# A change to a kernel

A Trainium2 kernel in Tile for eight cores. Each change is traced through the code before it is run; then its result is given, and at the end why.

## The reference

~~~python
import numpy as np
import jax
import jax.numpy as jnp
def _softmax(x, axis=-1):
    return jax.nn.softmax(x, axis=axis)
def _gelu(x):
    return jax.nn.gelu(x, approximate=True)
def _silu(x):
    return jax.nn.silu(x)
def _sigmoid(x):
    return jax.nn.sigmoid(x)
def _layernorm(x, axis=-1, eps=1e-05):
    m = jnp.mean(x, axis=axis, keepdims=True)
    v = jnp.var(x, axis=axis, keepdims=True)
    return (x - m) / jnp.sqrt(v + eps)
def _scatter_add(tgt, idx, src, axis=0):
    return tgt.at[idx].add(src)
def _segment_sum(src, seg, n):
    return jax.ops.segment_sum(src, seg, n)
kernel_name = 'mk_cond_seq_d1_seqx_r4_a1ac83'
def setup_float32(seed: int=0):
    np.random.seed(seed)
    _w = jnp.asarray
    def _rec_inputs():
        import jax
        import jax.numpy as jnp
        _rk = jax.random.key(0)
        x = -0.0002928 + 1 * jax.random.normal(jax.random.fold_in(_rk, 1), (8, 512, 256), jnp.float32)
        _lenS = 512 - jax.random.randint(jax.random.fold_in(_rk, 7), (8,), 0, max(1, 512 // 4) + 1, jnp.int32)
        _lenS2 = 512 - jax.random.randint(jax.random.fold_in(_rk, 8), (8,), 0, max(1, 512 // 4) + 1, jnp.int32)
        cond_1024 = 0.000887014 + 1.03683 * jax.random.normal(jax.random.fold_in(_rk, 11), (8, 256), jnp.float32)
        return (x, cond_1024)
    x, cond_1024 = _rec_inputs()
    def _L0_cond_setup():
        import math
        import jax, jax.numpy as jnp
        import numpy as np
        D_MODEL = 256
        N_HEADS = 16
        FFN_DIM = 1024
        EPS = 1e-05
        def _layernorm(x, w, b):
            mu = jnp.mean(x, axis=-1, keepdims=True)
            var = jnp.var(x, axis=-1, keepdims=True)
            return (x - mu) * jax.lax.rsqrt(var + EPS) * w + b
        def _modulate(x, shift, scale):
            return x * (1.0 + scale[:, None, :]) + shift[:, None, :]
        key = jax.random.key(0)
        ks = jax.random.split(key, 16)
        B, S, D, F = (2, 512, D_MODEL, FFN_DIM)
        s = 0.02
        return {'x': jax.random.normal(ks[0], (B, S, D), jnp.float32), 't_emb': jax.random.normal(ks[1], (B, D), jnp.float32), 'ln1_w': jnp.ones((D,), jnp.float32), 'ln1_b': jnp.zeros((D,), jnp.float32), 'ln2_w': jnp.ones((D,), jnp.float32), 'ln2_b': jnp.zeros((D,), jnp.float32), 'wq': jax.random.normal(ks[2], (D, D), jnp.float32) * s, 'bq': jnp.zeros((D,), jnp.float32), 'wk': jax.random.normal(ks[3], (D, D), jnp.float32) * s, 'bk': jnp.zeros((D,), jnp.float32), 'wv': jax.random.normal(ks[4], (D, D), jnp.float32) * s, 'bv': jnp.zeros((D,), jnp.float32), 'wo': jax.random.normal(ks[5], (D, D), jnp.float32) * s, 'bo': jnp.zeros((D,), jnp.float32), 'wt_attn': jax.random.normal(ks[6], (D, 2 * D), jnp.float32) * s, 'bt_attn': jnp.zeros((2 * D,), jnp.float32), 'wt_ffn': jax.random.normal(ks[7], (D, 2 * D), jnp.float32) * s, 'bt_ffn': jnp.zeros((2 * D,), jnp.float32), 'w1': jax.random.normal(ks[8], (D, F), jnp.float32) * s, 'b1': jnp.zeros((F,), jnp.float32), 'w2': jax.random.normal(ks[9], (F, D), jnp.float32) * s, 'b2': jnp.zeros((D,), jnp.float32)}
    _L0_cond_all = _L0_cond_setup()
    _L0_cond_in = {k: v for k, v in _L0_cond_all.items() if k in ('ln1_w', 'ln1_b', 'ln2_w', 'ln2_b', 'wq', 'bq', 'wk', 'bk', 'wv', 'bv', 'wo', 'bo', 'wt_attn', 'bt_attn', 'wt_ffn', 'bt_ffn', 'w1', 'b1', 'w2', 'b2')}
    del _L0_cond_all
    return {'x': x, 'cond_1024': cond_1024, 'L0_cond_ln1_w': _L0_cond_in['ln1_w'], 'L0_cond_ln1_b': _L0_cond_in['ln1_b'], 'L0_cond_ln2_w': _L0_cond_in['ln2_w'], 'L0_cond_ln2_b': _L0_cond_in['ln2_b'], 'L0_cond_wq': _L0_cond_in['wq'], 'L0_cond_bq': _L0_cond_in['bq'], 'L0_cond_wk': _L0_cond_in['wk'], 'L0_cond_bk': _L0_cond_in['bk'], 'L0_cond_wv': _L0_cond_in['wv'], 'L0_cond_bv': _L0_cond_in['bv'], 'L0_cond_wo': _L0_cond_in['wo'], 'L0_cond_bo': _L0_cond_in['bo'], 'L0_cond_wt_attn': _L0_cond_in['wt_attn'], 'L0_cond_bt_attn': _L0_cond_in['bt_attn'], 'L0_cond_wt_ffn': _L0_cond_in['wt_ffn'], 'L0_cond_bt_ffn': _L0_cond_in['bt_ffn'], 'L0_cond_w1': _L0_cond_in['w1'], 'L0_cond_b1': _L0_cond_in['b1'], 'L0_cond_w2': _L0_cond_in['w2'], 'L0_cond_b2': _L0_cond_in['b2']}
def reference_float32(x, cond_1024, L0_cond_ln1_w, L0_cond_ln1_b, L0_cond_ln2_w, L0_cond_ln2_b, L0_cond_wq, L0_cond_bq, L0_cond_wk, L0_cond_bk, L0_cond_wv, L0_cond_bv, L0_cond_wo, L0_cond_bo, L0_cond_wt_attn, L0_cond_bt_attn, L0_cond_wt_ffn, L0_cond_bt_ffn, L0_cond_w1, L0_cond_b1, L0_cond_w2, L0_cond_b2):
    import jax
    import jax.numpy as jnp
    def _L0_cond_ref(x, t_emb, ln1_w, ln1_b, ln2_w, ln2_b, wq, bq, wk, bk, wv, bv, wo, bo, wt_attn, bt_attn, wt_ffn, bt_ffn, w1, b1, w2, b2):
        import math
        import jax, jax.numpy as jnp
        import numpy as np
        D_MODEL = 256
        N_HEADS = 16
        FFN_DIM = 1024
        EPS = 1e-05
        def _layernorm(x, w, b):
            mu = jnp.mean(x, axis=-1, keepdims=True)
            var = jnp.var(x, axis=-1, keepdims=True)
            return (x - mu) * jax.lax.rsqrt(var + EPS) * w + b
        def _modulate(x, shift, scale):
            return x * (1.0 + scale[:, None, :]) + shift[:, None, :]
        B, S, D = x.shape
        H = N_HEADS
        hd = D // H
        residual = x
        xn = _layernorm(x, ln1_w, ln1_b)
        t_attn = t_emb @ wt_attn + bt_attn
        shift_a, scale_a = jnp.split(t_attn, 2, axis=-1)
        xn = _modulate(xn, shift_a, scale_a)
        q = (xn @ wq + bq).reshape(B, S, H, hd).transpose(0, 2, 1, 3)
        k = (xn @ wk + bk).reshape(B, S, H, hd).transpose(0, 2, 1, 3)
        v = (xn @ wv + bv).reshape(B, S, H, hd).transpose(0, 2, 1, 3)
        scores = jnp.einsum('bhqd,bhkd->bhqk', q, k) / math.sqrt(hd)
        attn = jax.nn.softmax(scores, axis=-1)
        out = jnp.einsum('bhqk,bhkd->bhqd', attn, v)
        out = out.transpose(0, 2, 1, 3).reshape(B, S, D)
        x = residual + (out @ wo + bo)
        residual = x
        xn = _layernorm(x, ln2_w, ln2_b)
        t_ffn = t_emb @ wt_ffn + bt_ffn
        shift_f, scale_f = jnp.split(t_ffn, 2, axis=-1)
        xn = _modulate(xn, shift_f, scale_f)
        h = jax.nn.gelu(xn @ w1 + b1, approximate=False)
        x = residual + (h @ w2 + b2)
        return x
    x = _L0_cond_ref(x, cond_1024, L0_cond_ln1_w, L0_cond_ln1_b, L0_cond_ln2_w, L0_cond_ln2_b, L0_cond_wq, L0_cond_bq, L0_cond_wk, L0_cond_bk, L0_cond_wv, L0_cond_bv, L0_cond_wo, L0_cond_bo, L0_cond_wt_attn, L0_cond_bt_attn, L0_cond_wt_ffn, L0_cond_bt_ffn, L0_cond_w1, L0_cond_b1, L0_cond_w2, L0_cond_b2)
    return x
_drawn_inputs = setup_float32
def setup_float32(seed=0):
    import zlib
    import numpy as np
    out = dict(_drawn_inputs(seed))
    spreads = {'L0_cond_ln1_w': (1.0, 0.6),
     'L0_cond_ln1_b': (0.0, 0.727),
     'L0_cond_ln2_w': (1.0, 0.6),
     'L0_cond_ln2_b': (0.0, 0.728),
     'L0_cond_bq': (0.0, 0.8),
     'L0_cond_bk': (0.0, 0.8),
     'L0_cond_bv': (0.0, 0.271),
     'L0_cond_bo': (0.0, 0.1),
     'L0_cond_bt_attn': (0.0, 0.75),
     'L0_cond_bt_ffn': (0.0, 0.483),
     'L0_cond_b1': (0.0, 0.1),
     'L0_cond_b2': (0.0, 0.1)}
    factors = {'L0_cond_wq': 8.0, 'L0_cond_wk': 8.0}
    for name, (base, spread) in spreads.items():
        noise = np.random.default_rng([zlib.crc32(name.encode()), seed]).standard_normal(out[name].shape)
        drawn = base * np.exp(spread * noise) if base else spread * noise
        out[name] = jnp.asarray(drawn.astype(out[name].dtype))
    for name, factor in factors.items():
        out[name] = (out[name] * factor).astype(out[name].dtype)
    return out
def setup_inputs():
    return {k: jnp.asarray(v).astype(jnp.bfloat16) for k, v in setup_float32(0).items()}
def reference(**inputs):
    out = reference_float32(**{k: v.astype(jnp.float32) for k, v in inputs.items()})
    return jax.tree.map(lambda v: v.astype(jnp.bfloat16), out)
~~~

## The kernel

This version passes the check below.

~~~python
import numpy as np
from contextlib import ExitStack
from concourse import bass, mybir, masks
from concourse.libnrt import PhysicalAddress, logical_to_physical_core_id
from concourse.kernels.custom_comms.operand import get_peer_info
DT = mybir.dt
BF = DT.bfloat16
F32 = DT.float32
AF = mybir.ActivationFunctionType
OP = mybir.AluOpType
AX = mybir.AxisListType
ET = mybir.EngineType
P = "L0_cond_"
EPS = 1e-5
def input_shard_spec():
    return {
        "x": (("core_a", "core_b", "hbm"), None, None),
        "cond_1024": (("core_a", "core_b", "hbm"), None),
    }
def chip_cores(arm):
    base = arm.logical - arm.logical % 8
    return arm.logical % 8, [
        PhysicalAddress.from_phys(logical_to_physical_core_id(base + r, arm.node_id_4), node_id=arm.node_id_4)
        for r in range(8)
    ]
def kernel(tc, ins, outs):
    nc = tc.nc
    out = outs[0]
    W = {k[len(P):]: v for k, v in ins.items() if k.startswith(P)}
    with ExitStack() as es:
        const = es.enter_context(tc.sbuf_pool(name="const", bufs=1))
        work = es.enter_context(tc.sbuf_pool(name="work", bufs=2))
        ppool = es.enter_context(tc.sbuf_pool(name="ppool", bufs=14))
        pS = es.enter_context(tc.psum_pool(name="pS", bufs=2))
        pE = es.enter_context(tc.psum_pool(name="pE", bufs=3))
        pO = es.enter_context(tc.psum_pool(name="pO", bufs=1))
        es.enter_context(tc.manual_schedule())
        every = const.tile([128, 8, 4, 256], BF, name="every")
        def row(ap, n):
            return ap[:].rearrange("(a b) -> a b", b=n)
        def wide(nm, c, d):
            t = const.tile([128, c, d], BF, name="w_" + nm)
            return t, W[nm][:, :].rearrange("(c p) d -> p c d", p=128)
        x = const.tile([128, 4, 256], BF, name="x")
        crows = const.tile([2, 128], BF, name="crows")
        rows = const.tile([8, 128], BF, name="rows")
        rows2 = const.tile([18, 128], BF, name="rows2")
        qkrows = const.tile([8, 128], BF, name="qkrows")
        brow = const.tile([1, 256], BF, name="brow")
        b2b = const.tile([128, 256], BF, name="b2b")
        rowoff = {}
        for base, lst in ((2, (("ln1_w", 2), ("ln1_b", 2), ("bt_attn", 4))),
                          (10, (("ln2_w", 2), ("ln2_b", 2), ("bt_ffn", 4), ("b1", 8), ("bv", 2)))):
            for nm, k in lst:
                rowoff[nm] = (base, k)
                base += k
        def load_row(eng, nm):
            o, k = rowoff[nm]
            t, o = (rows, o - 2) if o < 10 else (rows2, o - 10)
            eng.dma_start(out=t[o:o + k, :], in_=row(W[nm], 128))
        def load_qk(eng, i, nm):
            eng.dma_start(
                out=qkrows[4 * i:4 * i + 4, :].rearrange("g (j e) -> g j e", e=32)[:, :, 1:17],
                in_=W[nm][:].rearrange("(g j e) -> g j e", g=4, e=16))
        wta, wta_d = wide("wt_attn", 2, 512)
        w_q, wq_d = wide("wq", 2, 256)
        w_k, wk_d = wide("wk", 2, 256)
        wv, wv_d = wide("wv", 2, 256)
        wo, wo_d = wide("wo", 2, 256)
        wtf, wtf_d = wide("wt_ffn", 2, 512)
        w1, w1_d = wide("w1", 2, 1024)
        w2, w2_d = wide("w2", 8, 256)
        dummy = const.tile([128, 512], BF, name="dummy")
        nc.vector.memset(dummy[:], 0.0)
        nc.vector.memset(qkrows[:], 0.0)
        epsc = const.tile([128, 1], F32, name="epsc")
        nc.vector.memset(epsc[:], EPS)
        nhalf = const.tile([128, 1], F32, name="nhalf")
        nc.vector.memset(nhalf[:], -0.5)
        xsrc = ins["x"][0, :, :].rearrange("(p t) d -> p t d", t=4)
        nc.sync.dma_start(out=x[:, 0:2, :], in_=xsrc[:, 0:2, :])
        nc.scalar.dma_start(out=x[:, 2:4, :], in_=xsrc[:, 2:4, :])
        ident = const.tile([128, 128], BF, name="ident")
        masks.make_identity(nc, ident[:])
        nc.gpsimd.dma_start(out=w_k[:], in_=wk_d)
        nc.sync.dma_start(out=crows[:], in_=ins["cond_1024"][0, :].rearrange("(a b) -> a b", b=128))
        nc.scalar.dma_start(out=wta[:], in_=wta_d)
        load_row(nc.sync, "bt_attn")
        load_row(nc.sync, "ln1_w")
        load_row(nc.sync, "ln1_b")
        nc.gpsimd.dma_start(out=w_q[:], in_=wq_d)
        nc.scalar.preload_act_table_set("natural_log_exp_and_others")
        load_qk(nc.gpsimd, 1, "bk")
        load_qk(nc.gpsimd, 0, "bq")
        kadd = const.tile([128, 4], F32, name="kadd")
        nc.gpsimd.memset(kadd[:], 0.0)
        for j in range(4):
            nc.gpsimd.memset(kadd[32 * j:32 * j + 1, :], 1.0)
        wqp = const.tile([128, 2, 16, 32], BF, name="wqp")
        wkp = const.tile([128, 2, 16, 32], BF, name="wkp")
        nc.vector.memset(wkp[:], 0.0)
        nc.vector.memset(wqp[:], 0.0)
        ones = const.tile([1, 128], BF, name="ones")
        nc.vector.memset(ones[:], 1.0)
        for c in range(2):
            nc.gpsimd.tensor_copy(wkp[:, c, :, 1:17], w_k[:, c, :].rearrange("p (h e) -> p h e", e=16))
        for c in range(2):
            nc.gpsimd.tensor_copy(wqp[:, c, :, 1:17], w_q[:, c, :].rearrange("p (h e) -> p h e", e=16))
        nms = []
        for i in range(4):
            t = const.tile([128, 4, 32], BF, name=f"nm{i}")
            nc.gpsimd.memset(t[:], 0.0)
            nms.append(t)
        vaug = const.tile([128, 4, 16, 17], BF, name="vaug")
        nc.gpsimd.memset(vaug[:, :, :, 16:17], 1.0)
        cc = es.enter_context(tc.collective(replica_groups=[list(range(8))], shared_outs=[every[:]], sems=6))
        nc.sync.dma_start(out=wv[:], in_=wv_d)
        for nm in ("bt_ffn", "ln2_w", "ln2_b", "bv", "b1"):
            load_row(nc.sync, nm)
        nc.sync.dma_start(out=wtf[:], in_=wtf_d)
        nc.sync.dma_start(out=wo[:], in_=wo_d)
        nc.sync.dma_start(out=brow[:], in_=row(W["bo"], 256))
        nc.sync.dma_start(out=w1[:], in_=w1_d)
        nc.sync.dma_start(out=w2[:], in_=w2_d)
        nc.sync.dma_start(out=b2b[:], in_=W["b2"][:].partition_broadcast(128))
        vec = const.tile([128, 28], F32, name="vec")
        vecb = const.tile([128, 28], BF, name="vecb")
        qkb = const.tile([128, 8], F32, name="qkb")
        def col(nm):
            o, k = rowoff[nm]
            return vec[:, o:o + k]
        def modvec_pe(wt, nm, ps=None):
            if ps is None:
                ps = pE.tile([128, 4], F32, name="ps_t" + nm, tag="E")
            for j in range(4):
                for c in range(2):
                    nc.tensor.matmul(ps[:, j:j + 1], wt[:, c, j * 128:(j + 1) * 128], vecb[:, c:c + 1], start=(c == 0), stop=(c == 1))
            return ps
        def modvec_dve(ps, btname, wname, bname, nm, between=lambda: None):
            u = const.tile([128, 4], F32, name="u" + nm)
            nc.vector.tensor_add(u[:], ps[:, 0:4], col(btname))
            between()
            A = const.tile([128, 2], F32, name="A" + nm)
            B = const.tile([128, 2], F32, name="B" + nm)
            nc.vector.scalar_tensor_tensor(A[:], u[:, 2:4], 1.0, col(wname), op0=OP.add, op1=OP.mult)
            nc.vector.scalar_tensor_tensor(B[:], u[:, 2:4], 1.0, col(bname), op0=OP.add, op1=OP.mult)
            nc.vector.tensor_add(B[:], B[:], u[:, 0:2])
            return A, B
        OM = pO.tile([128, 512], F32, name="OM")
        def warm_s(n):
            ps = pS.tile([128, 2, 512], F32, name="S", tag="S")
            for _ in range(n):
                nc.tensor.matmul(ps[:, 0, :], dummy[:, 0:128], dummy[:], start=True, stop=True)
        def warm(n):
            for _ in range(n):
                S = pS.tile([128, 2, 512], F32, name="S", tag="S")
                nc.tensor.matmul(S[:, 0, :], dummy[:, 0:128], dummy[:], start=True, stop=True)
        z = const.tile([128, 4, 256], BF, name="z")
        st = const.tile([128, 4, 6], F32, name="st1")
        mv = const.tile([128, 4, 2], F32, name="mv1")
        rs = const.tile([128, 4], F32, name="rs1")
        for t in range(4):
            nc.vector.bn_stats(st[:, t, :], x[:, t, :])
        for t in range(4):
            nc.vector.bn_aggr(mv[:, t, :], st[:, t, :])
        warm(8)
        ps_c = pE.tile([128, 2], BF, name="ps_c", tag="E")
        nc.tensor.transpose(ps_c[:], crows[:, :], ident[0:2, 0:2])
        nc.scalar.copy(vecb[:, 0:2], ps_c[:])
        nc.scalar.activation(rs[:], mv[:, :, 1], AF.Ln, bias=epsc[:, 0:1])
        nc.scalar.activation(rs[:], rs[:], AF.Exp, scale=-0.5)
        ps1 = modvec_pe(wta, "1")
        warm(2)
        ps_r = pE.tile([128, 8], BF, name="ps_r", tag="E")
        nc.tensor.transpose(ps_r[:], rows[:, :], ident[0:8, 0:8])
        def zt(t):
            nc.vector.tensor_scalar(z[:, t, :], x[:, t, :], mv[:, t, 0:1], rs[:, t:t + 1], op0=OP.subtract, op1=OP.mult)
        zt(0)
        zt(1)
        nc.vector.tensor_copy(vec[:, 2:10], ps_r[:])
        zt(2)
        A1, B1 = modvec_dve(ps1, "bt_attn", "ln1_w", "ln1_b", "1", lambda: zt(3))
        ps_q = pS.tile([128, 8], BF, name="ps_q", tag="S")
        nc.tensor.transpose(ps_q[:], qkrows[:, :], ident[0:8, 0:8])
        nc.scalar.copy(qkb[:], ps_q[:])
        xnT = const.tile([128, 2, 512], BF, name="xnT")
        zT = [pE.tile([128, 512], BF, name=f"zT{c}", tag="E") for c in range(2)]
        for t in range(4):
            for c in range(2):
                nc.tensor.transpose(zT[c][:, t * 128:(t + 1) * 128], z[:, t, c * 128:(c + 1) * 128], ident[:])
        nc.vector.tensor_scalar(xnT[:, 0, :], zT[0][:], A1[:, 0:1], B1[:, 0:1], op0=OP.mult, op1=OP.add)
        nc.scalar.activation(xnT[:, 1, :], zT[1][:], AF.Identity, bias=B1[:, 1:2], scale=A1[:, 1:2])
        nc.gpsimd.tensor_add(qkb[:, 4:8], qkb[:, 4:8], kadd[:])
        warm(3)
        qT = [const.tile([128, 512], BF, name=f"qT{i}") for i in range(4)]
        kT = [const.tile([128, 512], BF, name=f"kT{i}") for i in range(4)]
        def proj(which, hg, eng, t0=0, t1=4):
            wp, lst, off = (wqp, qT, 0) if which == "q" else (wkp, kT, 4)
            ts_ = slice(t0 * 128, t1 * 128)
            ps = pE.tile([128, 512], F32, name="ps_qk", tag="E")
            for c in range(2):
                nc.tensor.matmul(ps[:, ts_], wp[:, c, 4 * hg:4 * hg + 4, :].rearrange("p h e -> p (h e)"), xnT[:, c, ts_], start=(c == 0), stop=(c == 1))
            bias = qkb[:, off + hg:off + hg + 1]
            if eng == "a":
                nc.scalar.activation(lst[hg][:, ts_], ps[:, ts_], AF.Identity, bias=bias)
            else:
                nc.vector.tensor_scalar_add(lst[hg][:, ts_], ps[:, ts_], bias)
        def vproj(half):
            ps = pE.tile([128, 2, 256], F32, name="ps_v", tag="E")
            for i in range(2):
                kt = 2 * half + i
                for c in range(2):
                    nc.tensor.matmul(ps[:, i, :], xnT[:, c, kt * 128:(kt + 1) * 128], wv[:, c, :], start=(c == 0), stop=(c == 1))
            nc.scalar.copy(vaug[:, 2 * half:2 * half + 2, :, 0:16], ps[:].rearrange("p k (h e) -> p k h e", e=16))
        proj("q", 0, "v", 0, 1)
        proj("k", 0, "a", 0, 2)
        proj("k", 0, "v", 2, 4)
        proj("q", 1, "v", 0, 1)
        proj("k", 1, "a")
        xb = const.tile([128, 4, 256], F32, name="xb")
        L = {}
        def late1():
            ps = OM[:, 0:9].bitcast(BF)
            nc.tensor.transpose(ps, rows2[:, :], ident[0:18, 0:18])
            nc.scalar.copy(vecb[:, 10:28], ps)
            nc.scalar.copy(vec[:, 10:28], ps)
        def late2():
            modvec_pe(wtf, "2", OM[:, 0:4])
        def late3():
            L["AB2"] = modvec_dve(OM[:, 0:4], "bt_ffn", "ln2_w", "ln2_b", "2")
        def late4():
            ps = OM[:, 0:256]
            o = rowoff["bv"][0]
            for c in range(2):
                nc.tensor.matmul(ps, vecb[:, o + c:o + c + 1].to_broadcast([128, 128]), wo[:, c, :], start=(c == 0), stop=False)
            nc.tensor.matmul(ps, ones[:, :], brow[:, :], start=False, stop=True)
            bob = const.tile([128, 256], F32, name="bob")
            nc.scalar.copy(bob[:], ps)
            for t in range(4):
                nc.gpsimd.tensor_add(xb[:, t, :], bob[:], x[:, t, :])
        x1 = const.tile([128, 4, 256], F32, name="x1")
        x1b = const.tile([128, 4, 256], F32, name="x1b")
        x2T = const.tile([128, 2, 512], BF, name="x2T")
        hT = const.tile([128, 8, 512], BF, name="hT")
        y = const.tile([128, 4, 256], BF, name="y")
        O = OM[:, 0:272].rearrange("p (h e) -> p h e", e=17)
        mT = OM[:, 272:400]
        Pb, Q2 = {}, {}
        flip = {}
        def pair(p):
            u = p // 2
            return u // 4, u % 4, 2 * ((p % 2) ^ flip[u])
        def s_pe(p):
            qt, hg, j0 = pair(p)
            S = pS.tile([128, 2, 512], F32, name="S", tag="S")
            for i in range(2):
                r = slice(32 * (j0 + i), 32 * (j0 + i) + 17)
                nc.tensor.matmul(S[:, i, :], qT[hg][r, qt * 128:(qt + 1) * 128], kT[hg][r, :], start=True, stop=True)
            return S
        def s_max(p, S):
            qt, hg, j0 = pair(p)
            nc.vector.tensor_reduce(nms[hg][:, j0:j0 + 2, 0], S[:], axis=AX.X, op=OP.max, negate=True)
        def shift(u, act=True):
            qt, hg = u // 4, u % 4
            nc.tensor.matmul(mT, nms[hg][:].rearrange("p j e -> p (j e)"), ident[:], start=True, stop=False)
            nc.tensor.matmul(mT, ident[:], qT[hg][:, qt * 128:(qt + 1) * 128], start=False, stop=True)
            q2 = work.tile([128, 128], BF, name="q2", bufs=4)
            (nc.scalar.copy if act else nc.vector.tensor_copy)(q2[:], mT)
            Q2[u] = q2
        Et = {}
        def scoresT_pe(p, wide=False):
            qt, hg, j0 = pair(p)
            if wide:
                ps = pS.tile([128, 2, 4, 128], F32, name="Ew", tag="S")
                Et[p] = ps, [ps[:, i] for i in range(2)]
            else:
                Et[p] = None, [pE.tile([128, 4, 128], F32, name="E", tag="E")[:] for i in range(2)]
            for kt in range(4):
                for i in range(2):
                    r = slice(32 * (j0 + i), 32 * (j0 + i) + 17)
                    nc.tensor.matmul(Et[p][1][i][:, kt, :], kT[hg][r, kt * 128:(kt + 1) * 128], Q2[p // 2][r, :], start=True, stop=True)
        def scoresT_act(p):
            j0 = pair(p)[2]
            both, each = Et[p]
            if both is not None:
                Pt = work.tile([128, 2, 4, 128], BF, name="Pw", bufs=3)
                nc.scalar.activation(Pt[:], both[:], AF.Exp, scale=0.25)
                Pb[(p // 2, j0)], Pb[(p // 2, j0 + 1)] = Pt[:, 0], Pt[:, 1]
                return
            for i in range(2):
                Pt = ppool.tile([128, 4, 128], BF, name="Pt")
                nc.scalar.activation(Pt[:], each[i], AF.Exp, scale=0.25)
                Pb[(p // 2, j0 + i)] = Pt[:]
        def scoresT(p):
            scoresT_pe(p)
            scoresT_act(p)
        def av(u, js=range(4)):
            hg = u % 4
            for j in js:
                Pt = Pb[(u, j)]
                h = 4 * hg + j
                for kt in range(4):
                    nc.tensor.matmul(O[:, h, :], Pt[:, kt, :], vaug[:, kt, h, :], start=(kt == 0), stop=(kt == 3))
        on = const.tile([128, 4, 16, 16], BF, name="on")
        oT = const.tile([128, 4, 2, 128], BF, name="oT")
        z2 = const.tile([128, 4, 256], BF, name="z2")
        st2 = const.tile([128, 4, 6], F32, name="st2")
        mv2 = const.tile([128, 4, 2], F32, name="mv2")
        rs2 = const.tile([128, 4], F32, name="rs2")
        def norm(t, h0=0, h1=16):
            rec = work.tile([128, h1 - h0], F32, name=f"rec{h1 - h0}")
            nc.vector.reciprocal(rec[:], O[:, h0:h1, 16])
            nc.vector.tensor_mul(on[:, t, h0:h1], O[:, h0:h1, 0:16], rec[:].unsqueeze(2).to_broadcast([128, h1 - h0, 16]))
        def oT_pe(ps, t0, t1):
            for t in range(t0, t1):
                o = on[:, t].rearrange("p h e -> p (h e)")
                for c in range(2):
                    nc.tensor.transpose(ps[:, t - t0, c, :], o[:, c * 128:(c + 1) * 128], ident[:])
        def oT_out(ps, t0, t1, act=False):
            if act:
                nc.scalar.copy(oT[:, t0:t1], ps)
            else:
                nc.vector.tensor_copy(oT[:, t0:t1], ps)
        def wo_pe(ps, t0, t1):
            for t in range(t0, t1):
                for c in range(2):
                    nc.tensor.matmul(ps[:, t - t0, :], oT[:, t, c, :], wo[:, c, :], start=(c == 0), stop=(c == 1))
        def wo_out(ps, t0, t1):
            nc.vector.tensor_add(x1[:, t0:t1, :], ps, xb[:, t0:t1, :])
            for t in range(t0, t1):
                nc.vector.bn_stats(st2[:, t, :], x1[:, t, :])
            for t in range(t0, t1):
                nc.vector.bn_aggr(mv2[:, t, :], st2[:, t, :])
        def addb2(t0, t1):
            nc.gpsimd.tensor_add(x1b[:, t0:t1, :], x1[:, t0:t1, :], b2b[:].unsqueeze(1).to_broadcast([128, t1 - t0, 256]))
        def rstd_pool(t, eng=None):
            (eng or nc.vector).tensor_scalar_add(rs2[:, t:t + 1], mv2[:, t, 1:2], EPS)
            nc.gpsimd.tensor_tensor(rs2[:, t:t + 1], rs2[:, t:t + 1], nhalf[:], op=OP.pow)
        def z2_out(t, eng):
            eng.tensor_scalar(z2[:, t, :], x1[:, t, :], mv2[:, t, 0:1], rs2[:, t:t + 1], op0=OP.subtract, op1=OP.mult)
        def post(t):
            rstd_pool(t, nc.gpsimd)
            z2_out(t, nc.gpsimd)
            addb2(t, t + 1)
        def z2T_pe(ps, t0, t1):
            for c in range(2):
                for t in range(t0, t1):
                    nc.tensor.transpose(ps[:, c, t - t0, :], z2[:, t, c * 128:(c + 1) * 128], ident[:])
        def z2T_out(ps, t0, t1):
            A2, B2 = L["AB2"]
            for c in range(2):
                nc.vector.tensor_scalar(x2T[:, c, t0 * 128:t1 * 128], ps[:, c].rearrange("p t q -> p (t q)"),
                                        A2[:, c:c + 1], B2[:, c:c + 1], op0=OP.mult, op1=OP.add)
        def w1_pe(ps, f, t0, t1, start=True, stop=True):
            for c in range(2):
                nc.tensor.matmul(ps, w1[:, c, f * 128:(f + 1) * 128], x2T[:, c, t0 * 128:t1 * 128], start=start and c == 0, stop=stop and c == 1)
        def gelu(ps, f, t0, t1):
            o = rowoff["b1"][0] + f
            nc.scalar.activation(hT[:, f, t0 * 128:t1 * 128], ps, AF.Gelu, bias=vec[:, o:o + 1])
        def w2_pe(ps, f, t, start, stop):
            nc.tensor.matmul(ps, hT[:, f, t * 128:(t + 1) * 128], w2[:, f, :], start=start, stop=stop)
        outv = out[:, :, :].rearrange("r (p t) d -> p r t d", t=4)
        def ship(i, t0, t1):
            for arm in tc.SwitchCoreId([ET.Pool, ET.SP], n=128):
                rank, pas = chip_cores(arm)
                masks_ = [None] + [get_peer_info(pas[r], pas[0]).peer_dma_mask for r in range(1, 8)]
                far = [r > 0 and bin(masks_[r]).count("1") < 16 for r in range(8)]
                if rank == 0:
                    if i == 0:
                        cc.wait_entry_barrier(synchronizes=[])
                    nc.sync.dma_start(out=outv[:, 0, t0:t1, :], in_=y[:, t0:t1, :])
                    for k in range(2):
                        rs_ = [r for r in range(1, 8) if far[r] == bool(k)]
                        inc = sum(bin(masks_[r]).count("1") for r in rs_)
                        if not rs_:
                            continue
                        runs = [[rs_[0], rs_[0] + 1]]
                        for r in rs_[1:]:
                            if r == runs[-1][1]:
                                runs[-1][1] += 1
                            else:
                                runs.append([r, r + 1])
                        cc.wait_inc(cc.sems[2 * i + k], inc, acquire=[every[:, a:b, t0:t1, :] for a, b in runs])
                        for a, b in runs:
                            nc.sync.dma_start(out=outv[:, a:b, t0:t1, :], in_=every[:, a:b, t0:t1, :])
                else:
                    p = get_peer_info(arm.pa, pas[0])
                    cc.remote_dma(every[:, rank, t0:t1, :], y[:, t0:t1, :], remote_sem=cc.sems[2 * i + far[rank]],
                                  pid=p.peer_pid, routing_id=p.peer_routing_id, dma_engine_mask=p.peer_dma_mask)
        plan = {}
        def at(t, fn, *a):
            plan.setdefault(t, []).append((fn, a))
        NP = 32
        LAG = 4
        at(0, proj, "k", 2, "a")
        at(0, proj, "q", 2, "a", 0, 1)
        at(1, proj, "k", 3, "a")
        at(1, proj, "q", 3, "a", 0, 1)
        at(2, vproj, 0)
        at(2, proj, "q", 0, "a", 1, 4)
        at(3, vproj, 1)
        at(3, proj, "q", 1, "a", 1, 4)
        at(1, late1)
        at(3, late2)
        at(4, late3)
        at(4, proj, "q", 2, "a", 1, 4)
        at(5, late4)
        at(6, proj, "q", 3, "a", 1, 4)
        R = {}
        def sslot(shape, dt, nm):
            return pS.tile(shape, dt, name=nm, tag="S")
        def eslot(shape, dt, nm):
            return pE.tile(shape, dt, name=nm, tag="E")
        def p1(t):
            ps = eslot([128, 1, 2, 128], BF, "oT_ps")
            oT_pe(ps, t, t + 1)
            oT_out(ps[:], t, t + 1, t < 2)
        def p2(t):
            R[t] = eslot([128, 1, 256], F32, "wo_ps")
            wo_pe(R[t], t, t + 1)
        def p3(t):
            wo_out(R[t][:], t, t + 1)
        def z2T01():
            R["z2"] = eslot([128, 2, 2, 128], BF, "z2_ps")
            z2T_pe(R["z2"], 0, 2)
        at(31, z2T01)
        for t in range(2):
            at(8 * t + 15, norm, t)
            at(8 * t + 17, p1, t)
            at(8 * t + 19, p2, t)
            at(8 * t + 19, p3, t)
            at(8 * t + 19, post, t)
        for u in range(12):
            at(2 * u + LAG + 4, av, u)
        for t in range(NP):
            if t % 2 == 1 and t >= 3:
                shift(t // 2 - 1)
            if t % 2 == 0:
                flip[t // 2] = 1 - pair(t - LAG)[2] // 2 if t >= LAG else 0
            S = s_pe(t)
            if t >= LAG:
                scoresT(t - LAG)
            s_max(t, S)
            for fn, a in plan.pop(t, []):
                fn(*a)
        assert not plan
        OB = OM[:, 0:128].bitcast(BF).rearrange("p (t c q) -> p t c q", t=1, c=2)
        OW = OM[:, 0:256].rearrange("p (t d) -> p t d", t=1)
        OZ = OM[:, 0:128].bitcast(BF).rearrange("p (c t q) -> p c t q", c=2, t=1)
        v = nc.vector
        scoresT_pe(28, True)
        scoresT_act(28)
        z2T_out(R["z2"], 0, 2)
        scoresT_pe(29, True)
        scoresT_act(29)
        shift(15, False)
        norm(2)
        scoresT_pe(30)
        scoresT_act(30)
        p1(2)
        av(12)
        p2(2)
        p3(2)
        h = [sslot([128, 4, 256], F32, "h_ps") for g in range(2)]
        def w1_01(f):
            w1_pe(h[f // 4][:, f % 4, :], f, 0, 2)
        w1_01(0)
        w1_01(1)
        scoresT_pe(31)
        scoresT_act(31)
        rstd_pool(2)
        z2_out(2, v)
        addb2(2, 3)
        w1_01(2)
        av(13)
        av(14)
        av(15)
        R["z2"] = eslot([128, 2, 1, 128], BF, "z2_ps")
        z2T_pe(R["z2"], 2, 3)
        norm(3)
        z2T_out(R["z2"], 2, 3)
        w1_01(3)
        for f in range(4):
            gelu(h[0][:, f, :], f, 0, 2)
        w1_01(4)
        oT_pe(OB, 3, 4)
        oT_out(OB, 3, 4)
        w1_01(5)
        wo_pe(OW, 3, 4)
        wo_out(OW, 3, 4)
        rstd_pool(3)
        z2_out(3, v)
        addb2(3, 4)
        w1_01(6)
        w1_01(7)
        for f in range(4, 8):
            gelu(h[1][:, f - 4, :], f, 0, 2)
        yp = eslot([128, 2, 256], F32, "y_ps")
        def w2_01(f):
            for t in range(2):
                w2_pe(yp[:, t, :], f, t, f == 0 and t == 0, f == 7 and t == 1)
        w2_01(0)
        w2_01(1)
        h2 = sslot([128, 8, 128], F32, "h_ps2")
        for f in range(8):
            w1_pe(h2[:, f, :], f, 2, 3)
        for f in range(8):
            gelu(h2[:, f, :], f, 2, 3)
        for f in range(2, 8):
            w2_01(f)
        v.tensor_add(y[:, 0:2, :], yp[:], x1b[:, 0:2, :])
        ship(0, 0, 2)
        z2T_pe(OZ, 3, 4)
        z2T_out(OZ, 3, 4)
        h3 = sslot([128, 8, 128], F32, "h_ps2")
        for f in range(8):
            w1_pe(h3[:, f, :], f, 3, 4)
        for f in range(8):
            gelu(h3[:, f, :], f, 3, 4)
        for t in (2, 3):
            ps = eslot([128, 256], F32, "y_ps2")
            for f in range(8):
                w2_pe(ps[:], f, t, f == 0, f == 7)
            v.tensor_add(y[:, t, :], ps[:], x1b[:, t, :])
            ship(t - 1, t, t + 1)
~~~

## The check

Each version is built for the chip and then run in the instruction-level simulator with its race detector on. The run must end, and the outputs must be finite and agree with the reference within bounds. A version can fail by a data race, a semaphore race, a deadlock, NaN or inf, wrong values, a read of memory that it has not written, or a refusal by the build. The simulator fills memory that was never written with NaN and refuses most reads of bytes that still belong to an earlier tile. Tile gives a tile its slot at its first write; tiles of one tag take their slots in the order in which the code first writes them, while other ready work may be reordered; a deadlock over slots is found when the kernel is built.

## Change 1, to the kernel above

~~~diff
--- before.py
+++ after.py
@@ -423,6 +423,7 @@
         def z2T01():
             R["z2"] = eslot([128, 2, 2, 128], BF, "z2_ps")
             z2T_pe(R["z2"], 0, 2)
+        at(29, norm, 2)
         at(31, z2T01)
         for t in range(2):
             at(8 * t + 15, norm, t)
@@ -430,8 +431,8 @@
             at(8 * t + 19, p2, t)
             at(8 * t + 19, p3, t)
             at(8 * t + 19, post, t)
-        for u in range(12):
-            at(2 * u + LAG + 4, av, u)
+        for u in range(13):
+            at(2 * u + LAG + 3 + (u in (4, 8)), av, u)
         for t in range(NP):
             if t % 2 == 1 and t >= 3:
                 shift(t // 2 - 1)
@@ -450,16 +451,14 @@
         v = nc.vector
         scoresT_pe(28, True)
         scoresT_act(28)
+        p1(2)
         z2T_out(R["z2"], 0, 2)
         scoresT_pe(29, True)
         scoresT_act(29)
         shift(15, False)
-        norm(2)
+        p2(2)
         scoresT_pe(30)
         scoresT_act(30)
-        p1(2)
-        av(12)
-        p2(2)
         p3(2)
         h = [sslot([128, 4, 256], F32, "h_ps") for g in range(2)]
         def w1_01(f):
~~~

### Trace

1. Hunks in order.
 - Hunk 1 adds `at(29, norm, 2)`. It touches `O` (the view of `OM`, one PSUM bank), `rec16` and `on[:, 2]`.
 - Hunk 2 runs `av` for u = 0..12 and moves it from step 2u+8 to 2u+7, plus 1 for u = 4 and 8. It touches `O`, `Pb` and `vaug`.
 - Hunk 3 moves `p1(2)` up behind `scoresT_act(28)`, moves `p2(2)` behind `shift(15, False)`, and drops the tail `norm(2)` and `av(12)`. It touches tag E of `pE`, `on`, `oT`.

2. Does `norm(2)` have its inputs at step 29? `norm` reads `O[:, h0:h1, 16]` and `O[:, h0:h1, 0:16]` with h0=0, h1=16. These are all sixteen heads of query tile 2, written by `av(8)`..`av(11)` since `hg = u % 4` and `h = 4 * hg + j`. Steps from `2 * u + LAG + 3 + (u in (4, 8))`:
 - u=0: 7; u=3: 13; u=4: 16; u=7: 21
 - u=8: 24; u=9: 25; u=10: 27; u=11: 29; u=12: 31.
 
 So `av(11)` and `norm(2)` fall in the same step, and order within the step decides.

3. Order within step 29. `at` does `plan.setdefault(t, []).append((fn, a))`, and the loop runs `for fn, a in plan.pop(t, []): fn(*a)`. The list is therefore in registration order. `at(29, norm, 2)` stands before `for u in range(13):`, so plan[29] is [norm(2), av(11)]. `norm(2)` is emitted first.

4. What does that read return? Heads 12..15 of `O` were last written by `av(7)` at step 21, for query tile 1, and read by `norm(1)` at step 23. Nothing writes columns 204..271 between that and `norm(2)`: `av(8)`..`av(10)` write heads 0..11, and `mT` is `OM[:, 272:400]`. The dependencies are traced in code order, so `av(11)` becomes a later writer that waits for the reads of `norm(2)`. The semaphores enforce the wrong order, so no race arises. The bytes are finite, written, and part of the same tile `OM`, so neither the NaN fill nor the stale-tile refusal applies.

5. Does any later line repair tile 2? The tail's `norm(2)` is deleted, and `p1(2)` transposes `on[:, 2]` as it stands. `av(11)`'s result is never read: `norm(3)` comes after `av(15)` has rewritten heads 12..15. So `on[:, 2, 12:16]` holds tile 1's attention rows, 64 of 256 columns for 128 queries.

6. Is the error large enough? The `wq` and `wk` factors of 8 make the softmax rather peaked, so attention outputs differ between queries, by roughly 0.5 per element. Through 64 rows of `wo` at 0.02 that gives about 0.02 * 8 * 0.5 = 0.08 on x1, for a quarter of all rows, against outputs near 1. This is far above bf16 rounding. The exact bounds are not printed.

7. Other `norm` steps. `norm(0)` at 15 follows `av(3)` at 13, and `av(4)` at 16 follows it. `norm(1)` at 23 lies between `av(7)` at 21 and `av(8)` at 24. Both hold; the added 1 separates these two cases, and there is none for tile 2's end.

8. Is `Pb` ready for the earlier `av`? Pair 2u+1 is exponentiated at step 2u+1+4 = 2u+5, before 2u+7. For u=12, pair 25 is at step 29 and `av(12)` at 31. `late4` uses `OM[:, 0:256]` at step 5, before `av(0)` at 7. `av(12)` overwrites heads 0..3 after `norm(2)` and before `norm(3)`. All in order.

9. Could slots of tag E deadlock first? Three slots: at step 31 E27a takes A, E27b takes B, z2_ps takes C. Then oT_ps takes A after the exp of pair 27, and wo_ps takes B. E30a takes A after `oT_out`, and E30b takes C after `z2T_out`. wo_ps leaves B at `p3(2)`, before `scoresT_pe(31)` needs it. VectorE's code order is `oT_out`, `z2T_out`, the `shift(15, False)` copy, then `wo_out`; none needs a later TensorE write. No cycle.

10. Accumulation bits: the PSUM page of the Trainium skill says a first matmul clears bits over the bank but not data. `shift(15)` starts in `OM`'s bank after `av(12)`'s groups have closed, so the data of heads 0..3 stays.

11. Weighing: the one finding is step 3's order, certain on every schedule because it is fixed at trace time. The build and the run should finish, and query tile 2 should come out finite but wrong through heads 12..15. The remaining doubt is the width of the unprinted bounds.

Verdict before the run: it gives wrong values (chance of passing: 4 in 100).

### Result

The version gave wrong values.

~~~text
AssertionError: relative error 6.577683e-02 > 2e-2
assert 0.06577683288906823 < 0.02
~~~

## Trying a fix

Step 3 found this fault. The relative error of 6.577683e-02 against 2e-2 fits `norm(2)` reading heads 12 to 15 before `av(11)`. The repair must emit it after `av(11)` and before `av(12)`; step 30 does this whatever the registration order.

~~~diff
--- before.py
+++ after.py
@@ -424,5 +424,5 @@
             R["z2"] = eslot([128, 2, 2, 128], BF, "z2_ps")
             z2T_pe(R["z2"], 0, 2)
-        at(29, norm, 2)
+        at(30, norm, 2)
         at(31, z2T01)
         for t in range(2):
~~~

`av(11)` stays at step 29 and `av(12)` at 31, so `norm(2)` at 30 reads all sixteen heads of query tile 2 and precedes the overwrite of heads 0 to 3. `p1(2)` still follows in the tail. The `shift` and `av(12)` of step 31 wait for reads whose inputs were issued earlier, so no cycle arises. No tile is added. The remaining risk is a fault in the unchanged tail's slot order over tag E, hidden by nothing seen so far. Chance of passing: 94 in 100.

The patched version passed the check.

The run confirms that `norm(2)` at step 30 gives values within the bound and that the tail builds and ends; the patched version was not run on a chip. The patch cures the fault, keeps all three hunks and gives up one step of the earlier `norm(2)`. Registering `at(29, norm, 2)` behind the `for u in range(13):` loop would mend it too and keep step 29; no run tested that.

## Why change 1 failed

The deciding rule is in the code: `plan` keeps registration order within a step, list order fixes trace order, and Tile orders the later write behind the earlier read. Before the change the two never met: `av(11)` stood at step 30 and `norm(2)` in the tail.

A chip would give wrong values too: the wrong order is in the program itself (not run on a chip).

The trace in hindsight. The forecast before the first run was right, by the right cause. Step 3 decided it: "plan[29] is [norm(2), av(11)]". Steps 2 and 4 hold as well. Step 6 rested on a guess, "roughly 0.5 per element", and on an unprinted bound; the result settles that doubt. Step 9's finding of no slot cycle agrees with both runs, which built the kernel and ended. The trace named no second fault, and the patched version showed none.

To carry over. When a change moves a reader into a step table that runs entries in registration order, compute the step of the last writer it needs; if both fall on one step, check which `at` call is executed first.
